# A change to a kernel

A Trainium2 kernel in raw Bass. Each change is traced through the code before it is run; then its result is given, and at the end why.

## The inputs

From the reference program:

~~~python
kernel_name = 'mk_xattn_ffn_d2_seqx_r8_2e4a65'
~~~

The reference program's inputs, by name, type and shape:

~~~text
x: float32 [16, 128, 128]
ctx_768: float32 [16, 128, 96]
L0_xattn_wq: float32 [128, 128]
L0_xattn_bq: float32 [128]
L0_xattn_wk: float32 [96, 128]
L0_xattn_bk: float32 [128]
L0_xattn_wv: float32 [96, 128]
L0_xattn_bv: float32 [128]
L0_xattn_wo: float32 [128, 128]
L0_xattn_bo: float32 [128]
L0_ffn_gate_w: float32 [8, 128]
L0_ffn_We: float32 [8, 128, 128]
L1_xattn_Wq: float32 [128, 1024]
L1_xattn_Wk: float32 [96, 1024]
L1_xattn_Wv: float32 [96, 1024]
L1_xattn_Wo: float32 [1024, 128]
L1_xattn_bo: float32 [128]
L1_xattn_q_down: float32 [128, 32]
L1_xattn_q_up: float32 [32, 1024]
L1_xattn_q_alpha: float32 [1]
L1_xattn_k_down: float32 [96, 32]
L1_xattn_k_up: float32 [32, 1024]
L1_xattn_k_alpha: float32 [1]
L1_xattn_v_down: float32 [96, 32]
L1_xattn_v_up: float32 [32, 1024]
L1_xattn_v_alpha: float32 [1]
L1_xattn_o_down: float32 [1024, 32]
L1_xattn_o_up: float32 [32, 128]
L1_xattn_o_alpha: float32 [1]
L1_xattn_Wk_ipa: float32 [96, 1024]
L1_xattn_Wv_ipa: float32 [96, 1024]
L1_ffn_router_w1: float32 [128, 128]
L1_ffn_router_w2: float32 [128, 16]
L1_ffn_w1: float32 [16, 128, 256]
L1_ffn_w2: float32 [16, 128, 256]
L1_ffn_w3: float32 [16, 256, 128]
~~~

## The kernel

This version passes the check below. Parts that the changes do not touch are left out, as marked.

~~~python
from contextlib import ExitStack
import concourse.bass as bass
from concourse import mybir
F32 = mybir.dt.float32
BF16 = mybir.dt.bfloat16
I32 = mybir.dt.int32
ALU = mybir.AluOpType
ACT = mybir.ActivationFunctionType
X = mybir.AxisListType.X
B, S, D = 16, 128, 128
C = 96
H = 16
D0 = D // H
D1 = 64
ID = H * D1
RANK = 32
IPA = 4
ORG = S - IPA
E0 = 8
E1, F1 = 16, 256
EG = E1 // 4
CAP = 32
EPS = 1e-5
CH = 4
NCH = H // CH
BANK = 512
def named(make, prefix, names):
    return type(prefix, (), {name: make(f"{prefix}_{name}") for name in names.split()})
def after(eng, sem, value):
    if not isinstance(value, int) or value >= 1:
        eng.wait_ge(sem, value)
def there(b):
    return not isinstance(b, int) or 0 <= b < B
def there_expert(e):
    return not isinstance(e, int) or e < E1
def pipelined(eng, body, before_last=None):
    for b in (-1, 0, 1):
        body(b, b % 2)
    with eng.Fori(0, (B - 4) // 2) as i:
        body(i * 2 + 2, 0)
        body(i * 2 + 3, 1)
    for b in (B - 2, B - 1, B):
        if b == B - 1 and before_last:
            before_last()
        body(b, b % 2)
def by_pairs(eng, body):
    with eng.Fori(0, B // 2) as i:
        body(i * 2, 0)
        body(i * 2 + 1, 1)
def build_program(nc, T, out):
    with ExitStack() as ctx:
        def sb(name, shape, dt=F32):
            return ctx.enter_context(nc.sbuf_tensor(name, shape, dt))
        def sem(name):
            return ctx.enter_context(nc.semaphore(name))
        bank = [ctx.enter_context(nc.psum_tensor(f"bank{n}", [128, BANK], F32)) for n in range(8)]
        MAXB = bank[0]
        SCB = bank[1:3]
        OB = bank[3:5]
        PB = bank[5:7]
        TB = bank[7]
        def blocks(b_, rows=128):
            return b_[0:rows, :].rearrange("p (g n) -> p g n", g=CH)
# ... lines 64 to 74 left out
            def __init__(self, name, size):
                self.tile, self.size = sb(name, [128, size]), size
                self.again()
            def again(self):
                self.at = 0
# ... lines 80 to 96 left out
        ctx_in = sb("ctx_in", [128, 2, C])
        xn = sb("xn", [128, 2, D])
# ... lines 99 to 101 left out
        q_bf = sb("q_bf", [128, 2, 128], BF16)
        kT = wide.take([128, 2, H, S])
        x_bf = sb("x_bf", [128, 2, 128], BF16)
        k_bf = late.take([128, 2, H, 128], BF16)
        qm = early.take([128, 2, H, 128])
        km_bf = early.take([128, 2, H, 128], BF16)
# ... lines 108 to 111 left out
        hmask = sb("hmask", [128, H])
# ... lines 113 to 169 left out
        wq1T, ipa_v_rows = oT[:, 0, :, :], oT[:, 1, :, :]
        wk1T = kT[:, 1, 0:8, 0:C]
        ipa_kT, ipa_vT = (kT[:, 0, 8 * n:8 * n + 8, :].rearrange("p c (b t j) -> p c b t j", b=B, t=2) for n in (0, 1))
        early.again()
        rw1 = early.take([D, D])
# ... lines 175 to 187 left out
        oh_bf = late.take([128, 2, EG, 128], BF16)
        late.at = late_mark
        sg = late.take([128, 2, 512])
        xT4, hT4 = pT, oT
        oh = kT
        wide.again()
        ohw = wide.take([128, B, EG, 128])
        probs = sb("probs", [128, 2, 128])
        ex_max = sb("ex_max", [128, 2, 1])
        ex_sum = sb("ex_sum", [128, 2, 1])
        top = sb("top", [128, 2, CAP])
        top_at = sb("top_at", [128, 2, CAP], mybir.dt.uint32)
        top_at_f = sb("top_at_f", [128, 2, CAP])
        slot_at = sb("slot_at", [128, B, EG])
        slot_w = sb("slot_w", [128, B, EG])
        ipa_v_dram = nc.dram_tensor("ipa_v_scratch", (B, 2 * IPA, 8, D), F32, kind="Internal").ap()
        block = ctx.enter_context(nc.Block())
        made = named(sem, "made", "consts ident pick hmask vm ones")
        got = named(sem, "got", "x0 x ctx0 ctx attn0 ffn0 attn1 ipa route stored")
        ln = named(sem, "ln", "stats mv veps rstd")
        phase_end = sem("phase_end")
        A = named(sem, "a", "ctx_in xn tr xc_T qk qm km v q_sb k_sb v_sb q_bf k_bf smax maxed negT negT_sb "
                            "score exp pv rsum o oTr oT_sb proj x_new stats")
        F = named(sem, "f", "gate_tr gateT lower xn tr xT logit step ex slot y ys0 ys1 ysum x_new stats")
        W = named(sem, "w", "turned downT alpha zeros made taken out back")
        Z = named(sem, "z", "ctx_in xn tr xc_T x_bf k0 k1 k2 k3 v0 v1 k0_sb k1_sb k2_sb k3_sb v0_sb v1_sb k_bf "
                            "smax maxed negT negT_sb score exp pv rsum o oTr0 oTr1 oT_sb proj x_new stats "
                            "ipa_score ipa_step ipa_sub ipa_exp ipa_p ipa_turn ipa_pT")
        R = named(sem, "r", "wide count xn tr xT hid h logit step ex turned slot")
        G = named(sem, "g", "xn row turned oh got xg")
        X1 = named(sem, "x", "w0 w1 w2 w3 gv silu h eo eo_act eo_dve")
        w_in = (X1.w0, X1.w1, X1.w2, X1.w3)
        Y = named(sem, "y", "sum x_new stored")
        FOLDS = 19
        def fold_bank(s):
            return OB[s] if s < 2 else bank[(6, 7, 0, 5)[(s - 2) % 4]]
        def engines_meet(eng, n):
            eng.drain().then_inc(phase_end, 1)
            eng.wait_ge(phase_end, 5 * n)
        def act_exp(act, Z, keys, width, b, j):
            act.wait_ge(Z.score, b * NCH + j + 1)
            after(act, Z.pv, b * NCH + j - 1)
            act.activation(pT[0:keys, j % 2, :, :], blocks(SCB[j % 2], keys), ACT.Exp,
                           scale=float(width) ** -0.5).then_inc(Z.exp, 1)
        def dve_max(dve, Z, f, j, column, keys):
            dve.wait_ge(Z.smax, f * NCH + j + 1)
            after(dve, Z.negT, f)
            dve.tensor_reduce(negmax[:, column:column + CH], blocks(MAXB)[:, :, 0:keys], X, ALU.max,
                              negate=True).then_inc(Z.maxed, 1)
        def dve_negmaxT(dve, Z, f, uf, to):
            dve.wait_ge(Z.negT, f + 1)
            dve.tensor_copy(negmaxT[0:H, uf, :], to[0:H, 0:128]).then_inc(Z.negT_sb, 1)
        def dve_xn(dve, Z, b, u):
            dve.tensor_scalar(xn[:, u, :], x_all[:, b, :], mv[:, b, 0:1], rstd[:, b, :],
                              ALU.subtract, ALU.mult).then_inc(Z.xn, 1)
        def dve_residual(dve, Z, t, add):
            dve.tensor_tensor(x_all[:, t, :], add, x_all[:, t, :], ALU.add).then_inc(Z.x_new, 1)
            dve.wait_ge(Z.x_new, t + 1)
        def dve_stats(dve, Z, t):
            dve.bn_stats(stats[:, t, :], x_all[:, t, :]).then_inc(Z.stats, 1)
        def pe_transpose_in(pe, Z, to, f, uf, freed):
            pe.wait_ge(Z.xn, f + 1)
            pe.wait_ge(Z.ctx_in, f + 1)
            after(pe, Z.v_sb, freed)
            pe.transpose(to[:, 0:128], xn[:, uf, :], ident[:, :])
            pe.transpose(to[0:C, 128:256], ctx_in[:, uf, :], ident[:, :]).then_inc(Z.tr, 1)
        def act_transposed_in(act, Z, of, f, uf):
            act.wait_ge(Z.tr, f + 1)
            act.activation(xT[:, uf, :], of[:, 0:128], ACT.Copy).then_inc(Z.xc_T, 1)
            act.activation(cT[:, uf, :], of[0:C, 128:256], ACT.Copy).then_inc(Z.xc_T, 1)
        def pool_ctx(pool, Z, b, u):
            after(pool, Z.tr, b - 1)
            pool.tensor_copy(ctx_in[:, u, :], ctx_all[:, b, :]).then_inc(Z.ctx_in, 1)
        def experts(eng, first, body):
            first(0, 0, 0)
            with eng.Fori(0, EG - 1) as i:
                for q in range(4):
                    body(i * 4 + q, i, q)
            for q in range(4):
                body(E1 - 4 + q, EG - 1, q)
        def rw2_of(b):
            return rw2_wide[:, 128 * (b % 8):128 * (b % 8) + 128]
        def eo_got(q, half, n):
            return bank[4 + 2 * (q % 2) + half][32 * n:32 * n + 32, 0:2 * D].rearrange("p (k d) -> p k d", k=2)
        def eo_rows(g, q, half, n):
            return eo_all[32 * q:32 * q + 32, :, :, :].rearrange("p (h k n) g d -> p h n g k d", h=2, k=2)[:, half, n, g, :, :]
        @block.sync
        def _(sp):
            def load(first, end, x_done, ctx_done):
                sp.dma_start(x_all[:, first:end, :], T["x"][first:end, :, :].rearrange("b s d -> s b d")).then_inc(x_done, 16)
                sp.dma_start(ctx_all[:, first:end, :], T["ctx_768"][first:end, :, :].rearrange("b s c -> s b c"))\
                    .then_inc(ctx_done, 16)
# ... lines 280 to 284 left out
            sp.dma_start(wv0[:, :], T["L0_xattn_wv"]).then_inc(got.attn0, 16)
            sp.dma_start(bv0[:, :], T["L0_xattn_bv"].rearrange("(a n) -> a n", a=1).broadcast_to((128, D))).then_inc(got.attn0, 16)
            sp.dma_start(wo0[0:64, :, :], T["L0_xattn_wo"].rearrange("(a p) n -> p a n", a=2)).then_inc(got.attn0, 16)
            sp.dma_start(wo0[64:65, 1, :], T["L0_xattn_bo"].rearrange("(a n) -> a n", a=1)).then_inc(got.attn0, 16)
# ... lines 289 to 294 left out
            sp.dma_start(ipa_v[H * IPA:H * IPA + 1, :, :], T["L1_xattn_bo"].rearrange("(a b n) -> a b n", a=1, b=1)
                         .broadcast_to((1, B, D))).then_inc(got.attn1, 16)
            for n, name in enumerate("qkvo"):
                sp.dma_start(alpha[:, n:n + 1], T[f"L1_xattn_{name}_alpha"].rearrange("(a n) -> a n", a=1)
                             .broadcast_to((128, 1))).then_inc(got.attn1, 16)
            for n, (name, rows) in enumerate((("q", D), ("k", C), ("v", C))):
                sp.dma_start(down[0:rows, n, :], T[f"L1_xattn_{name}_down"]).then_inc(got.attn1, 16)
                sp.dma_start(up[:, n, :], T[f"L1_xattn_{name}_up"]).then_inc(got.attn1, 16)
            sp.dma_start(down_o[:, :, :], T["L1_xattn_o_down"].rearrange("(c p) r -> p c r", p=128)).then_inc(got.attn1, 16)
            sp.dma_start(up_o[:, :], T["L1_xattn_o_up"]).then_inc(got.attn1, 16)
            sp.dma_start(ctx_ipa[:, :], T["ctx_768"][:, ORG:S, :].rearrange("b j c -> b j c")).then_inc(got.attn1, 16)
            sp.dma_start(wki[:, :], T["L1_xattn_Wk_ipa"]).then_inc(got.attn1, 16)
            sp.dma_start(wvi[:, :], T["L1_xattn_Wv_ipa"]).then_inc(got.attn1, 16)
# ... lines 308 to 317 left out
            def expert_weights(e, q):
                for slot, w in ((ew1, "L1_ffn_w1"), (ew2, "L1_ffn_w2")):
                    sp.dma_start(slot[:, q, :], T[w][e, :, :]).then_inc(w_in[q], 16)
                sp.dma_start(ew3[:, q, :, :], T["L1_ffn_w3"].rearrange("e (c p) n -> e p c n", p=128)[e, :, :, :])\
                    .then_inc(w_in[q], 16)
# ... lines 323 to 336 left out
        def _(pool):
# ... lines 338 to 341 left out
            for m in (ident, ident_bf):
                pool.affine_select(out=m[:, :], in_=m[:, :], compare_op=ALU.not_equal, fill=1.0, base=0,
                                   pattern=[[-1, 128]], channel_multiplier=1).then_inc(made.ident, 1)
            pool.memset(hmask[:, :], 1.0).then_inc(made.hmask, 1)
            for base, way in ((0, 1), (D0 - 1, -1)):
                pool.wait_ge(made.hmask, 1 if way == 1 else 2)
                pool.affine_select(out=hmask[:, :], in_=hmask[:, :], compare_op=ALU.is_ge, fill=0.0, base=base,
                                   pattern=[[-D0 * way, H]], channel_multiplier=way).then_inc(made.hmask, 1)
            pool.memset(negmax[:, :], 0.0).then_inc(made.consts, 1)
            def rstds(n, first, end):
                pool.wait_ge(ln.veps, 2 * n - 1 if first == 0 else 2 * n)
                pool.tensor_tensor(rstd[:, first:end, 0], veps[:, first:end], minus_half[:, first:end], ALU.pow)\
                    .then_inc(ln.rstd, 1)
            pool.wait_ge(got.ctx0, 16)
            pool_ctx(pool, A, 0, 0)
            pool_ctx(pool, A, 1, 1)
            rstds(1, 0, 2)
            pool.memset(pick[:, :, :], 0.0).then_inc(made.pick, 1)
            pool.wait_ge(made.pick, 1)
            pool.affine_select(out=pick[:, :, :], in_=pick[:, :, :], compare_op=ALU.not_equal, fill=1.0,
                               base=0, pattern=[[-1, H], [0, 128]], channel_multiplier=1).then_inc(made.pick, 1)
            rstds(1, 2, B)
            pool.wait_ge(got.ctx, 16)
            def body(b, u):
                if there(b + 2) and not (isinstance(b, int) and b == -1):
                    pool_ctx(pool, A, b + 2, u)
            pipelined(pool, body)
            rstds(2, 0, B - 2)
            rstds(2, B - 2, B)
            engines_meet(pool, 1)
            pool.memset(ipa_kT, 0.0).then_inc(W.zeros, 1)
            pool.memset(ipa_vT, 0.0).then_inc(W.zeros, 1)
            pool.memset(lower[:, :, :], 1.0).then_inc(F.lower, 1)
            pool.wait_ge(F.lower, 1)
            pool.affine_select(out=lower[:, :, :], in_=lower[:, :, :], compare_op=ALU.is_ge, fill=0.0, base=-1,
                               pattern=[[1, E0], [-1, E0]], channel_multiplier=0).then_inc(F.lower, 1)
            pool.wait_ge(W.made, 19)
            pool.memset(v1[:, :, :, D1:D1 + 1], 1.0)
            rstds(3, 0, B - 2)
            rstds(3, B - 2, B)
            engines_meet(pool, 2)
            def body(b, u):
                f, uf = b + 1, 1 - u
                if isinstance(b, int) and b == -1:
                    pool_ctx(pool, Z, 0, 0)
                    pool_ctx(pool, Z, 1, 1)
                if there(b + 2) and not (isinstance(b, int) and b == -1):
                    pool_ctx(pool, Z, b + 2, u)
            pipelined(pool, body)
# ... lines 391 to 396 left out
            pool.tensor_copy(rw2_wide[:, :].rearrange("p (b n) -> p b n", b=8)[:, :, 0:E1],
                             rw2[:, :].unsqueeze(1).broadcast_to((D, 8, E1))).then_inc(R.wide, 1)
            rstds(4, 0, B - 2)
            rstds(4, B - 2, B)
            engines_meet(pool, 3)
            def body(b, u):
                pool.wait_ge(R.tr, 4)
                after(pool, G.got, b - 1)
                pool.tensor_copy(xn[:, u, :], xn_all[:, b, :]).then_inc(G.xn, 1)
            body(0, 0)
            body(1, 1)
# ... lines 408 to 413 left out
        def _(dve):
# ... lines 415 to 419 left out
            def variances(stats_done, n, first, end):
                dve.wait_ge(stats_done, end)
                for b in range(first, end):
                    dve.bn_aggr(mv[:, b, :], stats[:, b, :]).then_inc(ln.mv, 1)
                dve.wait_ge(ln.mv, (n - 1) * B + end)
                dve.tensor_scalar(veps[:, first:end], mv[:, first:end, 1], EPS, None, ALU.add).then_inc(ln.veps, 1)
            def first_statistics(first, end, loaded):
                dve.wait_ge(loaded, 16)
                for b in range(first, end):
                    dve_stats(dve, ln, b)
                variances(ln.stats, 1, first, end)
            first_statistics(0, 2, got.x0)
            dve.wait_ge(ln.rstd, 1)
            dve_xn(dve, A, 0, 0)
            dve.wait_ge(got.attn0, 16 * 8)
            dve.wait_ge(made.consts, 2)
            dve.wait_ge(made.hmask, 3)
            def norm(t, ut):
                dve.wait_ge(A.pv, t * NCH + NCH)
                dve.reciprocal(rsum0[:, ut, :, :], OB[ut][64:128, 0:256].rearrange("p (a n) -> p a n", a=2))\
                    .then_inc(A.rsum, 1)
                dve.wait_ge(A.rsum, t + 1)
                dve.tensor_tensor(o0T[0:64, ut, :, :], OB[ut][0:64, 0:256].rearrange("p (a n) -> p a n", a=2),
                                  rsum0[:, ut, :, :], ALU.mult).then_inc(A.o, 1)
            def body(b, u):
                f, t, uo = b + 1, b - 1, 1 - u
                if isinstance(b, int) and b == 0:
                    first_statistics(2, B, got.x)
                if there(t):
                    norm(t, uo)
                if there(f):
                    dve.wait_ge(A.q_sb, f + 1)
                    dve.tensor_tensor(qm[:, uo, :, :], qT[:, uo, :].unsqueeze(1).broadcast_to((128, H, 128)),
                                      hmask[:, :].unsqueeze(2).broadcast_to((128, H, 128)), ALU.mult)\
                        .then_inc(A.qm, 1)
                    dve.wait_ge(A.v, f + 1)
                    dve.tensor_tensor(vm[:, uo, :, :, 0:D0],
                                      PB[1][:, 0:D].rearrange("p (a h d) -> p a h d", a=2, h=8),
                                      bv0[:, :].rearrange("p (a h d) -> p a h d", a=2, h=8), ALU.add)\
                        .then_inc(A.v_sb, 1)
                if there(t):
                    dve.wait_ge(A.proj, t + 1)
                    dve_residual(dve, A, t, TB[:, 0:D])
                if there(f):
                    dve_max(dve, A, f, 0, 0, S)
                if there(t):
                    dve_stats(dve, A, t)
                if there(f):
                    for j in range(1, NCH):
                        dve_max(dve, A, f, j, CH * j, S)
                    dve_negmaxT(dve, A, f, uo, TB)
                if isinstance(b, int) and b == 0:
                    dve.wait_ge(ln.rstd, 2)
                if there(b + 2):
                    dve_xn(dve, A, b + 2, u)
            pipelined(dve, body, lambda: variances(A.stats, 2, 0, B - 2))
            variances(A.stats, 2, B - 2, B)
            engines_meet(dve, 1)
            dve.wait_ge(F.gate_tr, 1)
            dve.tensor_copy(gateT[:, :], TB[:, 0:E0]).then_inc(F.gateT, 1)
            dve.wait_ge(F.lower, 2)
            for b in range(B):
                if b in (0, B - 2):
                    dve.wait_ge(ln.rstd, 3 if b == 0 else 4)
                dve.tensor_scalar(xn0[:, b, :], x_all[:, b, :], mv[:, b, 0:1], rstd[:, b, :],
                                  ALU.subtract, ALU.mult).then_inc(F.xn, 1)
            steps = 0
            def step(ins):
                nonlocal steps
                steps += 1
                ins.then_inc(F.step, 1)
                dve.wait_ge(F.step, steps)
            each, pairs = (128, B, E0), (128, B, E0, E0)
            dve.wait_ge(F.logit, 4)
            step(dve.tensor_copy(lg[:, :, :], PB[0][:, 0:B * E0].rearrange("p (b e) -> p b e", b=B)))
            step(dve.tensor_reduce(top0[:, :], lg[:, :, :], X, ALU.max))
            step(dve.tensor_tensor(ew[:, :, :], lg[:, :, :], top0[:, :].unsqueeze(2).broadcast_to(each), ALU.subtract))
            mine = lg[:, :, :].unsqueeze(3).broadcast_to(pairs)
            other = lg[:, :, :].unsqueeze(2).broadcast_to(pairs)
            step(dve.tensor_tensor(tie[:, :, :, :], other, mine, ALU.is_ge))
            step(dve.tensor_tensor(tie[:, :, :, :], tie[:, :, :, :], lower[:, :, :].unsqueeze(1).broadcast_to(pairs),
                                   ALU.mult))
            step(dve.tensor_tensor(beat[:, :, :, :], other, mine, ALU.is_gt))
            step(dve.tensor_tensor(beat[:, :, :, :], beat[:, :, :, :], tie[:, :, :, :], ALU.max))
            step(dve.tensor_reduce(nbeat[:, :, :], beat[:, :, :, :], X, ALU.add))
            dve.wait_ge(F.ex, 1)
            step(dve.scalar_tensor_tensor(ew[:, :, :], nbeat[:, :, :], 1.5, ew[:, :, :], ALU.is_lt, ALU.mult))
            step(dve.tensor_reduce(wsum[:, :], ew[:, :, :], X, ALU.add))
            step(dve.reciprocal(wsum[:, :], wsum[:, :]))
            step(dve.tensor_tensor(ffn_w[:, :, :], ew[:, :, :], wsum[:, :].unsqueeze(2).broadcast_to(each), ALU.mult))
            def body(b, u):
                t, half = b - 1, E0 // 2
                if there(b):
                    dve.wait_ge(F.y, b + 1)
                    dve.tensor_tensor(ys[:, u, half:E0, :], blocks((SCB, OB)[u][1]),
                                      ffn_w[:, b, half:E0].unsqueeze(2).broadcast_to((128, half, D)), ALU.mult)\
                        .then_inc(F.ys1, 1)
                if there(t):
                    dve.wait_ge(F.ysum, t + 1)
                    dve_residual(dve, F, t, ysum[:, 1 - u, :])
                if there(b):
                    dve.wait_ge(F.ys1, b + 1)
                    dve.wait_ge(F.ys0, 4 * b + 4)
                    dve.tensor_reduce(ysum[:, u, :], ys[:, u, :, :].rearrange("p e d -> p d e"), X, ALU.add)\
                        .then_inc(F.ysum, 1)
                if there(t):
                    dve_stats(dve, F, t)
# ... lines 527 to 536 left out
            engines_meet(dve, 2)
            dve.wait_ge(ln.rstd, 6)
            dve_xn(dve, Z, 0, 0)
            def norm(b, u, j):
                dve.wait_ge(Z.pv, b * NCH + j + 1)
                got_o = OB[j % 2][:, 0:CH * (D1 + 1)].rearrange("p (h d) -> p h d", h=CH)
                sums = rsum[:, u, CH * j:CH * j + CH]
                dve.reciprocal(sums, got_o[:, :, D1]).then_inc(Z.rsum, 1)
                dve.wait_ge(Z.rsum, b * NCH + j + 1)
                dve.tensor_tensor(o[:, u, CH * D1 * j:CH * D1 * (j + 1)].rearrange("p (h d) -> p h d", h=CH),
                                  got_o[:, :, 0:D1], sums.unsqueeze(2).broadcast_to((128, CH, D1)), ALU.mult)\
                    .then_inc(Z.o, 1)
            def ipa_scores(f, uf):
                dve.wait_ge(Z.ipa_score, f + 1)
                sc = TB[:, 0:H * IPA].rearrange("p (h j) -> p h j", h=H)
                dve.tensor_reduce(ipa_max[:, uf, :], sc, X, ALU.max).then_inc(Z.ipa_step, 1)
                dve.wait_ge(Z.ipa_step, f * 3 + 1)
                dve.tensor_tensor(ipa_s[:, uf, :, :], sc, ipa_max[:, uf, :].unsqueeze(2).broadcast_to((128, H, IPA)),
                                  ALU.subtract).then_inc(Z.ipa_sub, 1)
            def ipa_norm(f, uf):
                dve.wait_ge(Z.ipa_exp, f + 1)
                dve.tensor_reduce(ipa_sum[:, uf, :], ipa_s[:, uf, :, :], X, ALU.add).then_inc(Z.ipa_step, 1)
                dve.wait_ge(Z.ipa_step, f * 3 + 2)
                dve.reciprocal(ipa_sum[:, uf, :], ipa_sum[:, uf, :]).then_inc(Z.ipa_step, 1)
                dve.wait_ge(Z.ipa_step, f * 3 + 3)
                dve.tensor_tensor(ipa_s[:, uf, :, :], ipa_s[:, uf, :, :],
                                  ipa_sum[:, uf, :].unsqueeze(2).broadcast_to((128, H, IPA)), ALU.mult)\
                    .then_inc(Z.ipa_p, 1)
            def body(b, u):
                f, t, uo = b + 1, b - 1, 1 - u
                if there(t):
                    norm(t, uo, 3)
                if there(f):
                    ipa_scores(f, uo)
                    dve.wait_ge(Z.k0, f + 1)
                    dve.tensor_copy(kT[:, uo, 0:4, 0:ORG], blocks(PB[0])[:, :, 0:ORG]).then_inc(Z.k0_sb, 1)
                if there(b):
                    norm(b, u, 0)
                if there(f):
                    dve.wait_ge(Z.k2, f + 1)
                    dve.tensor_copy(kT[:, uo, 8:12, 0:ORG], blocks(PB[0])[:, :, 0:ORG]).then_inc(Z.k2_sb, 1)
                    ipa_norm(f, uo)
                if there(t):
                    dve.wait_ge(Z.proj, t + 1)
                    dve_residual(dve, Z, t, TB[:, 0:D])
                if there(f):
                    dve_max(dve, Z, f, 0, 0, ORG)
                if there(t):
                    dve_stats(dve, Z, t)
                if there(f):
                    dve.wait_ge(Z.v0, f + 1)
                    dve.tensor_copy(v1[0:ORG, uo, 0:8, 0:D1], PB[0][0:ORG, :].rearrange("p (h d) -> p h d", h=8))\
                        .then_inc(Z.v0_sb, 1)
                if there(b):
                    norm(b, u, 1)
                if there(f):
                    dve_max(dve, Z, f, 1, CH, ORG)
                    dve_max(dve, Z, f, 2, 2 * CH, ORG)
                    dve.wait_ge(Z.ipa_turn, f + 1)
                    dve.tensor_copy(ipa_pT[0:H * IPA, uo, :], TB[0:H * IPA, 0:128]).then_inc(Z.ipa_pT, 1)
                if there(b):
                    norm(b, u, 2)
                if there(f):
                    dve_max(dve, Z, f, 3, 3 * CH, ORG)
                    dve_negmaxT(dve, Z, f, uo, MAXB)
                if there(b + 2):
                    dve_xn(dve, Z, b + 2, u)
            pipelined(dve, body, lambda: variances(Z.stats, 4, 0, B - 2))
            variances(Z.stats, 4, B - 2, B)
            engines_meet(dve, 3)
            for b in range(B):
                if b in (0, B - 2):
                    dve.wait_ge(ln.rstd, 7 if b == 0 else 8)
                dve.tensor_scalar(xn_all[:, b, :], x_all[:, b, :], mv[:, b, 0:1], rstd[:, b, :],
                                  ALU.subtract, ALU.mult).then_inc(R.xn, 1)
            steps = 0
            def ready():
                nonlocal steps
                after(dve, R.step, steps - 1)
                steps += 1
            for t in range(2):
                dve.wait_ge(R.logit, t + 1)
                ready()
                dve.tensor_reduce(ex_max[:, t, :], bank[4 + t][:, 0:128], X, ALU.max, negate=True).then_inc(R.step, 1)
            for t in range(2):
                dve.wait_ge(R.ex, t + 1)
                ready()
                dve.tensor_reduce(ex_sum[:, t, :], probs[:, t, :], X, ALU.add).then_inc(R.step, 1)
# ... lines 625 to 627 left out
            for t in range(2):
                ready()
                dve.tensor_scalar(probs[:, t, :], probs[:, t, :], ex_sum[:, t, :], None, ALU.mult).then_inc(R.step, 1)
            for n in range(CAP // 8):
                eight = slice(8 * n, 8 * n + 8)
# ... lines 633 to 654 left out
            for t in range(2):
                ready()
                dve.tensor_scalar(top[:, t, :], top[:, t, :], ex_sum[:, t, :], None, ALU.mult).then_inc(R.step, 1)
            for t in range(2):
                dve.wait_ge(R.turned, t + 1)
# ... lines 660 to 665 left out
            def body(b, u):
                after(dve, G.turned, b - 1)
                for g in range(EG):
                    ins = dve.tensor_scalar(oh_bf[:, u, g, :], count[:, :], slot_at[:, b, g:g + 1], None, ALU.is_equal)
                ins.then_inc(G.row, 1)
# ... lines 671 to 676 left out
            def gated(e, g, q):
                for c in range(2):
                    dve.wait_ge(X1.silu, 2 * e + c + 1)
                    dve.tensor_tensor(hs[:, q % 2, c, :], sg[:, c, :], bank[2 * c + 1][:, :], ALU.mult)\
                        .then_inc(X1.h, 1)
            def body(e, g, q):
                if there_expert(e + 1):
                    gated(e + 1, g, q + 1)
                for k in range(EG):
                    dve.tensor_scalar(ohw[:, e, k, :], count[:, :], slot_at[:, e, k:k + 1],
                                      slot_w[:, e, k:k + 1], ALU.is_equal, ALU.mult)
                dve.wait_ge(X1.eo, e + 1)
                for n in range(4):
                    ins = dve.tensor_copy(eo_rows(g, q, 1, n), eo_got(q, 1, n))
                ins.then_inc(X1.eo_dve, 1)
# ... lines 692 to 698 left out
                    dve.tensor_tensor(x_all[:, b, :], bank[u][:, 0:D], x_all[:, b, :], ALU.add).then_inc(Y.x_new, 1)
        @block.scalar
        def _(act):
            act.preload_act_table(ACT.Exp)
            act.wait_ge(got.attn0, 16 * 8)
            act.wait_ge(made.hmask, 3)
            def body(b, u):
                f, uf = b + 1, 1 - u
                if there(f):
                    act_transposed_in(act, A, PB[1], f, uf)
                if there(b):
                    act_exp(act, A, S, D0, b, 0)
                if there(f):
                    act.wait_ge(A.qk, f + 1)
                    act.activation(qT[:, uf, :], PB[0][:, 0:128], ACT.Identity, bias=bq0[:, :])\
                        .then_inc(A.q_sb, 1)
                    act.activation(q_bf[:, uf, :], PB[0][:, 0:128], ACT.Identity, bias=bq0[:, :])\
                        .then_inc(A.q_bf, 1)
                    act.activation(kT[:, uf, 0, :], PB[0][:, 128:256], ACT.Identity, bias=bk0[:, :])\
                        .then_inc(A.k_sb, 1)
                    act.wait_ge(A.k_sb, f + 1)
                    for h in range(H):
                        if h == 8 and there(b):
                            act_exp(act, A, S, D0, b, 1)
                        ins = act.activation(km_bf[:, uf, h, :], kT[:, uf, 0, :], ACT.Copy, scale=hmask[:, h:h + 1])
                        if h % CH == CH - 1:
                            ins.then_inc(A.km, 1)
                elif there(b):
                    act_exp(act, A, S, D0, b, 1)
                if there(b):
                    act_exp(act, A, S, D0, b, 2)
                    act_exp(act, A, S, D0, b, 3)
            pipelined(act, body)
            engines_meet(act, 1)
            act.wait_ge(got.attn1, 16 * 20)
            act.activation(alpha[:, :], alpha[:, :], ACT.Copy, scale=1.0 / RANK).then_inc(W.alpha, 1)
            act.wait_ge(W.alpha, 1)
            act.wait_ge(W.turned, 3)
            for n, rows in enumerate((D, C, C)):
                act.activation(downT[:, n, 0:rows], blocks(PB[0], RANK)[:, n, 0:rows], ACT.Copy,
                               scale=alpha[0:RANK, n:n + 1]).then_inc(W.downT, 1)
            for n in range(2):
                act.activation(downT[:, 3 + 4 * n:7 + 4 * n, :], blocks(SCB[n], RANK), ACT.Copy,
                               scale=alpha[0:RANK, 3:4]).then_inc(W.downT, 1)
# ... lines 743 to 775 left out
            for n in range(4):
                act.wait_ge(F.tr, n + 1)
                act.activation(xT0[:, 4 * n:4 * n + 4, :], blocks((TB, MAXB)[n % 2]), ACT.Copy).then_inc(F.xT, 1)
            act.wait_ge(F.step, 3)
# ... lines 780 to 793 left out
            def body(b, u):
                f, t, uo = b + 1, b - 1, 1 - u
                if there(f):
                    act_transposed_in(act, Z, TB, f, uo)
                    act.wait_ge(Z.xc_T, 2 * f + 1)
                    act.activation(x_bf[:, uo, :], xT[:, uo, :], ACT.Copy).then_inc(Z.x_bf, 1)
                if there(b):
                    act_exp(act, Z, ORG, D1, b, 0)
                if there(t):
                    for half, done in enumerate((Z.oTr0, Z.oTr1)):
                        act.wait_ge(done, t + 1)
                        act.activation(oT[:, uo, 4 * half:4 * half + 4, :], blocks(PB[half]), ACT.Copy)\
                            .then_inc(Z.oT_sb, 1)
                if there(b):
                    act_exp(act, Z, ORG, D1, b, 1)
                if there(f):
                    act.wait_ge(Z.ipa_sub, f + 1)
                    act.activation(ipa_s[:, uo, :, :], ipa_s[:, uo, :, :], ACT.Exp, scale=D1 ** -0.5)\
                        .then_inc(Z.ipa_exp, 1)
                    for n, (done, copied, other) in enumerate(((Z.k1, Z.k1_sb, Z.k0_sb), (Z.k3, Z.k3_sb, Z.k2_sb))):
                        act.wait_ge(done, f + 1)
                        act.activation(kT[:, uo, 8 * n + 4:8 * n + 8, 0:ORG], blocks(PB[1])[:, :, 0:ORG], ACT.Copy)\
                            .then_inc(copied, 1)
                        act.wait_ge(other, f + 1)
                        act.wait_ge(copied, f + 1)
                        after(act, Z.smax, (f - 1) * NCH)
                        act.activation(k_bf[:, uo, 8 * n:8 * n + 8, 0:ORG], kT[:, uo, 8 * n:8 * n + 8, 0:ORG], ACT.Copy)\
                            .then_inc(Z.k_bf, 1)
                if there(b):
                    act_exp(act, Z, ORG, D1, b, 2)
                if there(f):
                    act.wait_ge(Z.v1, f + 1)
                    act.activation(v1[0:ORG, uo, 8:16, 0:D1], PB[1][0:ORG, :].rearrange("p (h d) -> p h d", h=8),
                                   ACT.Copy).then_inc(Z.v1_sb, 1)
                if there(b):
                    act_exp(act, Z, ORG, D1, b, 3)
# ... lines 830 to 832 left out
            for n in range(4):
                act.wait_ge(R.tr, n + 1)
                act.activation(xT4[:, n % 2, :, :], blocks(bank[n % 2]), ACT.Copy).then_inc(R.xT, 1)
                act.wait_ge(R.hid, n + 1)
# ... lines 837 to 840 left out
            def body(b, u):
                t = b - 1
                if there(b):
                    act.wait_ge(G.turned, b + 1)
                    after(act, G.got, b - 1)
                    act.activation(oh[:, u, 0:4, 0:128], blocks(bank[u]), ACT.Copy).then_inc(G.oh, 1)
                if there(t):
                    act.wait_ge(G.got, t + 1)
                    act.activation(xgT[:, t, :, :], bank[2 + (1 - u)][:, :].rearrange("p (e s) -> p e s", e=E1), ACT.Copy)\
                        .then_inc(G.xg, 1)
# ... lines 851 to 858 left out
            def silus(e, g, q):
                for c in range(2):
                    act.wait_ge(X1.gv, 2 * e + c + 1)
                    after(act, X1.h, 2 * e + c - 1)
                    act.activation(sg[:, c, :], bank[2 * c][:, :], ACT.Silu).then_inc(X1.silu, 1)
            def body(e, g, q):
                if there_expert(e + 1):
                    silus(e + 1, g, q + 1)
                act.wait_ge(X1.eo, e + 1)
                for n in range(4):
                    ins = act.activation(eo_rows(g, q, 0, n), eo_got(q, 0, n), ACT.Copy)
                ins.then_inc(X1.eo_act, 1)
            act.drain().then_inc(X1.eo_act, 2)
            experts(act, silus, body)
            engines_meet(act, 5)
        @block.tensor
        def _(pe):
            pe.wait_ge(made.ident, 4)
            pe.wait_ge(made.ones, 2)
            pe.wait_ge(got.attn0, 16 * 8)
            def maxima(f, uf, j):
                pe.wait_ge(A.km, f * NCH + j + 1)
                after(pe, A.maxed, f * NCH + j)
                pe.matmul(blocks(MAXB), q_bf[:, uf, :], km_bf[:, uf, CH * j:CH * j + CH, :],
                          start=True, stop=True).then_inc(A.smax, 1)
            def scores(b, u, j):
                if isinstance(b, int) and b == 0:
                    pe.wait_ge(made.pick, 2)
                if j == 0:
                    pe.wait_ge(A.negT_sb, b + 1)
                    pe.wait_ge(A.qm, b + 1)
                    pe.wait_ge(A.k_sb, b + 1)
                after(pe, A.exp, b * NCH + j - 1)
                for g in range(CH):
                    h = CH * j + g
                    to = blocks(SCB[j % 2])[:, g, :]
                    pe.matmul(to, pick[0:H, h, :], negmaxT[0:H, u, :], start=True, stop=False)
                    mm = pe.matmul(to, kT[:, u, 0, :], qm[:, u, h, :], start=False, stop=True)
                mm.then_inc(A.score, 1)
            def values(b, u, j):
                pe.wait_ge(A.exp, b * NCH + j + 1)
                if isinstance(b, int) and b == 0:
                    pe.wait_ge(made.vm, 2)
                if j == 0:
                    pe.wait_ge(A.v_sb, b + 1)
                    after(pe, A.o, b - 1)
                half = j // 2
                for g in range(CH):
                    h = CH * (j % 2) + g
                    own = vm[:, u, half, :, :].rearrange("p h c -> p (h c)")[:, 128 * h:128 * h + 128]
                    mm = pe.matmul(OB[u][:, half * 128:half * 128 + 128], own, pT[:, j % 2, g, :],
                                   start=(h == 0), stop=(h == 7))
                mm.then_inc(A.pv, 1)
            def body(b, u):
                f, t, uo = b + 1, b - 1, 1 - u
                if there(f):
                    pe_transpose_in(pe, A, PB[1], f, uo, f)
                if there(b):
                    scores(b, u, 0)
                if there(f):
                    pe.wait_ge(A.xc_T, 2 * f + 2)
                    after(pe, A.km, f * NCH)
                    pe.matmul(PB[0][:, 0:128], wq0[:, :], xT[:, uo, :], start=True, stop=True)
                    pe.matmul(PB[0][:, 128:256], wk0[:, :], cT[:, uo, :], start=True, stop=True).then_inc(A.qk, 1)
                    pe.matmul(PB[1][:, 0:D], cT[:, uo, :], wv0[:, :], start=True, stop=True).then_inc(A.v, 1)
                if there(b):
                    scores(b, u, 1)
                if there(t):
                    pe.wait_ge(A.o, t + 1)
                    if there(f):
                        after(pe, A.negT_sb, f)
                    pe.matmul(TB[:, 0:D], o0T[0:64, uo, 0, :], wo0[0:64, 0, :], start=True, stop=False)
                    pe.matmul(TB[:, 0:D], o0T[:, uo, 1, :], wo0[:, 1, :], start=False, stop=True).then_inc(A.proj, 1)
                if there(b):
                    values(b, u, 0)
                if there(f):
                    maxima(f, uo, 0)
                if there(b):
                    scores(b, u, 2)
                if there(f):
                    maxima(f, uo, 1)
                if there(b):
                    values(b, u, 1)
                if there(f):
                    maxima(f, uo, 2)
                if there(b):
                    scores(b, u, 3)
                if there(f):
                    maxima(f, uo, 3)
                if there(b):
                    values(b, u, 2)
                if there(f):
                    after(pe, A.x_new, f - 1)
                    pe.wait_ge(A.maxed, f * NCH + NCH)
                    pe.matmul(TB[0:H, 0:128], negmax[:, 0:H], ident_bf[:, :], start=True, stop=True)\
                        .then_inc(A.negT, 1)
                if there(b):
                    values(b, u, 3)
# ... lines 957 to 968 left out
            def turned_weights(n, w, part, rows, to):
                for c in range(4):
                    block_c = slice(128 * (4 * n + c), 128 * (4 * n + c) + 128)
                    pe.matmul(to[:, rows * c:rows * c + rows], w[:, block_c], ident[0:rows, 0:rows], start=True, stop=False)
                    mm = pe.matmul(to[:, rows * c:rows * c + rows], up[:, part, block_c], downT[:, part, 0:rows],
                                   start=False, stop=True)
                return mm
# ... lines 976 to 1020 left out
            def logits(n):
                pe.wait_ge(F.xT, n + 1)
                for b in range(4 * n, 4 * n + 4):
                    mm = pe.matmul(PB[0][:, E0 * b:E0 * b + E0], xT0[:, b, :], gateT[:, :], start=True, stop=True)
                mm.then_inc(F.logit, 1)
            for n in range(4):
                pe.wait_ge(F.xn, 4 * n + 4)
                after(pe, F.xT, n - 1)
                for k in range(4):
                    mm = pe.transpose(blocks((TB, MAXB)[n % 2])[:, k, :], xn0[:, 4 * n + k, :], ident[:, :])
                mm.then_inc(F.tr, 1)
                if n >= 1:
                    logits(n - 1)
# ... lines 1034 to 1049 left out
            engines_meet(pe, 2)
            def maxima(f, uf, j):
                if j == 0:
                    pe.wait_ge(Z.x_bf, f + 1)
                pe.wait_ge(Z.k_bf, 2 * f + 1 + j // 2)
                after(pe, Z.maxed, f * NCH + j)
                pe.matmul(blocks(MAXB)[:, :, 0:ORG], x_bf[:, uf, :], k_bf[:, uf, CH * j:CH * j + CH, 0:ORG],
                          start=True, stop=True).then_inc(Z.smax, 1)
            def scores(b, u, j):
                if j == 0:
                    for s in (Z.negT_sb, Z.k0_sb, Z.k1_sb, Z.k2_sb, Z.k3_sb):
                        pe.wait_ge(s, b + 1)
                after(pe, Z.exp, b * NCH + j - 1)
                for g in range(CH):
                    h = CH * j + g
                    to = blocks(SCB[j % 2], ORG)[:, g, :]
                    pe.matmul(to, pick[0:H, h, 0:ORG], negmaxT[0:H, u, :], start=True, stop=False)
                    mm = pe.matmul(to, kT[:, u, h, 0:ORG], xT[:, u, :], start=False, stop=True)
                mm.then_inc(Z.score, 1)
            def values(b, u, j):
                pe.wait_ge(Z.exp, b * NCH + j + 1)
                if j == 0:
                    pe.wait_ge(Z.v0_sb, b + 1)
                    pe.wait_ge(Z.v1_sb, b + 1)
                after(pe, Z.o, b * NCH + j - 1)
                for g in range(CH):
                    mm = pe.matmul(OB[j % 2][:, (D1 + 1) * g:(D1 + 1) * (g + 1)], pT[0:ORG, j % 2, g, :],
                                   v1[0:ORG, u, CH * j + g, :], start=True, stop=True)
                mm.then_inc(Z.pv, 1)
            def keys(n, uf, f, done, freed_by):
                after(pe, *freed_by)
                for g in range(CH):
                    mm = pe.matmul(blocks(PB[n % 2])[:, g, 0:ORG], mT[:, CH * n + g, :], cT[:, uf, 0:ORG],
                                   start=True, stop=True)
                mm.then_inc(done, 1)
            def body(b, u):
                f, t, uo = b + 1, b - 1, 1 - u
                if there(f):
                    pe.wait_ge(Z.xn, f + 1)
                    pe.wait_ge(Z.ctx_in, f + 1)
                    after(pe, Z.ipa_pT, f)
                    pe.transpose(TB[:, 0:128], xn[:, uo, :], ident[:, :])
                    pe.transpose(TB[0:C, 128:256], ctx_in[:, uo, :], ident[:, :]).then_inc(Z.tr, 1)
                if there(b):
                    scores(b, u, 0)
                if there(t):
                    pe.wait_ge(Z.o, t * NCH + NCH)
                    pe.wait_ge(Z.v0_sb, t + 2) if there(b) else None
                    pe.wait_ge(Z.v1_sb, t + 2) if there(b) else None
                    for half, done in enumerate((Z.oTr0, Z.oTr1)):
                        for c in range(4):
# ... lines 1101 to 1105 left out
                if there(f):
                    pe.wait_ge(Z.xc_T, 2 * f + 2)
                    pe.matmul(TB[:, 0:H * IPA], xT[:, uo, :], ipa_k[:, f, :], start=True, stop=True)\
                        .then_inc(Z.ipa_score, 1)
# ... lines 1110 to 1153 left out
                if there(f):
                    pe.wait_ge(Z.maxed, f * NCH + NCH)
                    pe.matmul(MAXB[0:H, 0:128], negmax[:, 0:H], ident_bf[:, :], start=True, stop=True).then_inc(Z.negT, 1)
            pipelined(pe, body)
            engines_meet(pe, 3)
            pe.wait_ge(R.wide, 2)
            def turn(n):
                pe.wait_ge(R.xn, 4 * n + 4)
                after(pe, R.xT, n - 1)
                for k in range(4):
                    mm = pe.transpose(blocks(bank[n % 2])[:, k, :], xn_all[:, 4 * n + k, :], ident[:, :])
                mm.then_inc(R.tr, 1)
            turn(0)
            for n in range(4):
# ... lines 1168 to 1187 left out
            def body(b, u):
                t = b - 1
                if there(b):
                    pe.wait_ge(G.row, b + 1)
                    after(pe, G.oh, b - 1)
                    for g in range(EG):
                        mm = pe.matmul(blocks(bank[u])[:, g, :], oh_bf[:, u, g, :], ident_bf[:, :],
                                       start=True, stop=True)
                    mm.then_inc(G.turned, 1)
                if there(t):
                    pe.wait_ge(G.oh, t + 1)
                    pe.wait_ge(G.xn, t + 1)
                    after(pe, G.xg, t - 1)
                    pe.matmul(bank[2 + (1 - u)][:, :], xn[:, 1 - u, :], oh[:, 1 - u, 0:4, 0:128], start=True, stop=True)\
                        .then_inc(G.got, 1)
# ... lines 1203 to 1209 left out
            def inner(e, g, q):
                pe.wait_ge(w_in[q % 4], 48 * (g + q // 4 + 1))
                for c in range(2):
                    after(pe, X1.h, 2 * e + c - 1)
                    for n, w in enumerate((ew1, ew2)):
                        mm = pe.matmul(bank[2 * c + n][:, :], w[:, q % 4, 128 * c:128 * c + 128], xgT[:, :, e, :],
                                       start=True, stop=True)
                    mm.then_inc(X1.gv, 1)
            def body(e, g, q):
                if there_expert(e + 1):
                    inner(e + 1, g, q + 1)
                pe.wait_ge(X1.h, 2 * e + 2)
                pe.wait_ge(X1.eo_act, e + 1)
                pe.wait_ge(X1.eo_dve, e + 1)
                for k in range(4):
                    for c in range(2):
                        mm = pe.matmul(bank[4 + 2 * (q % 2) + k // 2][:, D * (k % 2):D * (k % 2) + D],
                                       hs[:, q % 2, c, 128 * k:128 * k + 128], ew3[:, q % 4, c, :],
                                       start=(c == 0), stop=(c == 1))
                mm.then_inc(X1.eo, 1)
# ... lines 1230 to 1237 left out
def kernel(**inputs):
# ... lines 1239 to 1243 left out
    for name, value in inputs.items():
        a = _np.ascontiguousarray(value)
        arrays[f"in_{name}_dram"] = a
        tensors[name] = nc.dram_tensor(f"in_{name}_dram", a.shape, mybir.dt.from_np(a.dtype), kind="ExternalInput").ap()
    out = nc.dram_tensor("out_0_dram", (B, S, D), F32, kind="ExternalOutput").ap()
# ... lines 1249 to 1252 left out
~~~

## The check

Each version is built for the chip and then run in the instruction-level simulator with its race detector on. The run must end, and the outputs must be finite and agree with the reference within bounds. A version can fail by a data race, a semaphore race, a deadlock, NaN or inf, wrong values, a read of memory that it has not written, or a refusal by the build. The simulator fills memory that was never written with NaN and refuses most reads of bytes that still belong to an earlier tile. The race detector takes semaphore waits and drains, with what follows from them, as order. Queue order serves between TensorE's matmuls and transposes, except in the row-tile case below; on another engine it does not order a compute instruction's write after an earlier compute instruction's read, whatever the distance. It also counts as data races, when nothing orders them, two engines on one PSUM bank and 32-partition quadrant, reads included; two matmuls from different row tiles of one tiling mode into one bank and quadrant; and two Pool instructions in which different Q7 cores both read or both write the same 16 partitions, the cores being counted from each operand's start partition. A wait on an engine's compute instruction covers its earlier compute instructions. Most reads of SBUF or PSUM bytes last written under another tensor's name are refused, padding included.

## Change 1, to the kernel above

~~~diff
--- before.py
+++ after.py
@@ -206,7 +206,7 @@
         got = named(sem, "got", "x0 x ctx0 ctx attn0 ffn0 attn1 ipa route stored")
         ln = named(sem, "ln", "stats mv veps rstd")
         phase_end = sem("phase_end")
-        A = named(sem, "a", "ctx_in xn tr xc_T qk qm km v q_sb k_sb v_sb q_bf k_bf smax maxed negT negT_sb "
+        A = named(sem, "a", "ctx_in xn tr xc_T qk qm km km_pool v q_sb k_sb v_sb q_bf k_bf smax maxed negT negT_sb "
                             "score exp pv rsum o oTr oT_sb proj x_new stats")
         F = named(sem, "f", "gate_tr gateT lower xn tr xT logit step ex slot y ys0 ys1 ysum x_new stats")
         W = named(sem, "w", "turned downT alpha zeros made taken out back")
@@ -360,9 +360,18 @@
             pool.wait_ge(made.pick, 1)
             pool.affine_select(out=pick[:, :, :], in_=pick[:, :, :], compare_op=ALU.not_equal, fill=1.0,
                                base=0, pattern=[[-1, H], [0, 128]], channel_multiplier=1).then_inc(made.pick, 1)
-            rstds(1, 2, B)
-            pool.wait_ge(got.ctx, 16)
             def body(b, u):
+                f, uf = b + 1, 1 - u
+                if isinstance(b, int) and b == 0:
+                    rstds(1, 2, B)
+                    pool.wait_ge(got.ctx, 16)
+                if there(f):
+                    pool.wait_ge(A.k_sb, f + 1)
+                    after(pool, A.smax, (f - 1) * NCH)
+                    half = (128, H // 2, 128)
+                    pool.tensor_tensor(km_bf[:, uf, H // 2:H, :], kT[:, uf, 0, :].unsqueeze(1).broadcast_to(half),
+                                       hmask[:, H // 2:H].unsqueeze(2).broadcast_to(half), ALU.mult)\
+                        .then_inc(A.km_pool, 1)
                 if there(b + 2) and not (isinstance(b, int) and b == -1):
                     pool_ctx(pool, A, b + 2, u)
             pipelined(pool, body)
@@ -457,21 +466,21 @@
                                       PB[1][:, 0:D].rearrange("p (a h d) -> p a h d", a=2, h=8),
                                       bv0[:, :].rearrange("p (a h d) -> p a h d", a=2, h=8), ALU.add)\
                         .then_inc(A.v_sb, 1)
-                if there(t):
-                    dve.wait_ge(A.proj, t + 1)
-                    dve_residual(dve, A, t, TB[:, 0:D])
-                if there(f):
-                    dve_max(dve, A, f, 0, 0, S)
-                if there(t):
-                    dve_stats(dve, A, t)
-                if there(f):
-                    for j in range(1, NCH):
-                        dve_max(dve, A, f, j, CH * j, S)
-                    dve_negmaxT(dve, A, f, uo, TB)
                 if isinstance(b, int) and b == 0:
                     dve.wait_ge(ln.rstd, 2)
                 if there(b + 2):
                     dve_xn(dve, A, b + 2, u)
+                if there(t):
+                    dve.wait_ge(A.proj, t + 1)
+                    dve_residual(dve, A, t, TB[:, 0:D])
+                if there(f):
+                    dve_max(dve, A, f, 0, 0, S)
+                if there(t):
+                    dve_stats(dve, A, t)
+                if there(f):
+                    for j in range(1, NCH):
+                        dve_max(dve, A, f, j, CH * j, S)
+                    dve_negmaxT(dve, A, f, uo, TB)
             pipelined(dve, body, lambda: variances(A.stats, 2, 0, B - 2))
             variances(A.stats, 2, B - 2, B)
             engines_meet(dve, 1)
@@ -589,18 +598,18 @@
                         .then_inc(Z.v0_sb, 1)
                 if there(b):
                     norm(b, u, 1)
+                if there(b + 2):
+                    dve_xn(dve, Z, b + 2, u)
                 if there(f):
                     dve_max(dve, Z, f, 1, CH, ORG)
                     dve_max(dve, Z, f, 2, 2 * CH, ORG)
                     dve.wait_ge(Z.ipa_turn, f + 1)
                     dve.tensor_copy(ipa_pT[0:H * IPA, uo, :], TB[0:H * IPA, 0:128]).then_inc(Z.ipa_pT, 1)
+                    dve_max(dve, Z, f, 3, 3 * CH, ORG)
                 if there(b):
                     norm(b, u, 2)
                 if there(f):
-                    dve_max(dve, Z, f, 3, 3 * CH, ORG)
                     dve_negmaxT(dve, Z, f, uo, MAXB)
-                if there(b + 2):
-                    dve_xn(dve, Z, b + 2, u)
             pipelined(dve, body, lambda: variances(Z.stats, 4, 0, B - 2))
             variances(Z.stats, 4, B - 2, B)
             engines_meet(dve, 3)
@@ -717,8 +726,8 @@
                     act.activation(kT[:, uf, 0, :], PB[0][:, 128:256], ACT.Identity, bias=bk0[:, :])\
                         .then_inc(A.k_sb, 1)
                     act.wait_ge(A.k_sb, f + 1)
-                    for h in range(H):
-                        if h == 8 and there(b):
+                    for h in range(H // 2):
+                        if h == 4 and there(b):
                             act_exp(act, A, S, D0, b, 1)
                         ins = act.activation(km_bf[:, uf, h, :], kT[:, uf, 0, :], ACT.Copy, scale=hmask[:, h:h + 1])
                         if h % CH == CH - 1:
@@ -877,7 +886,10 @@
             pe.wait_ge(made.ones, 2)
             pe.wait_ge(got.attn0, 16 * 8)
             def maxima(f, uf, j):
-                pe.wait_ge(A.km, f * NCH + j + 1)
+                if j < 2:
+                    pe.wait_ge(A.km, 2 * f + j + 1)
+                else:
+                    pe.wait_ge(A.km_pool, f + 1)
                 after(pe, A.maxed, f * NCH + j)
                 pe.matmul(blocks(MAXB), q_bf[:, uf, :], km_bf[:, uf, CH * j:CH * j + CH, :],
                           start=True, stop=True).then_inc(A.smax, 1)
@@ -917,7 +929,7 @@
                     scores(b, u, 0)
                 if there(f):
                     pe.wait_ge(A.xc_T, 2 * f + 2)
-                    after(pe, A.km, f * NCH)
+                    after(pe, A.km, 2 * f)
                     pe.matmul(PB[0][:, 0:128], wq0[:, :], xT[:, uo, :], start=True, stop=True)
                     pe.matmul(PB[0][:, 128:256], wk0[:, :], cT[:, uo, :], start=True, stop=True).then_inc(A.qk, 1)
                     pe.matmul(PB[1][:, 0:D], cT[:, uo, :], wv0[:, :], start=True, stop=True).then_inc(A.v, 1)
~~~

### Trace

1. The hunks, in order.
 - The A group gains the semaphore `km_pool`.
 - Pool, first attention: `rstds(1, 2, B)` and the `got.ctx` wait move into the b=0 trip. Each trip with an f gains a `tensor_tensor` writing `km_bf[:, uf, 8:16, :]` from `kT[:, uf, 0, :]` and `hmask`.
 - DVE, first attention: `dve_xn(b + 2)` and its `ln.rstd` wait move ahead of the residual, the maxima and `dve_negmaxT`.
 - DVE, second attention: `dve_xn` moves after `norm(b, u, 1)`, and `dve_max` of j=3 moves ahead of `norm(b, u, 2)`.
 - ACT: the mask loop shrinks to heads 0..7, with `act_exp(b, 1)` at h==4.
 - PE: `maxima` waits `A.km` at 2f+j+1 for j<2 and `A.km_pool` at f+1 otherwise. The guard on PB[0] becomes `after(pe, A.km, 2 * f)`.

2. Semaphore space. Counting the printed names: made 6, got 10, ln 4, phase_end 1, A 28, F 16, W 8, Z 40, R 12, G 6, X1 12, Y 3. That is 146, below the 256 the Trainium skill's overview states.

3. Legality of the Pool operation. Both inputs are views of shape (128, 8, 128): `kT` with a zero step on heads, `hmask[:, 8:16]` with a zero step on columns. The output is bf16 SBUF of the same shape. All operands start at partition 0 and none is in PSUM, so each Q7 core stays in its own 16 partitions. The product is k times 0 or 1, rounded to bf16, as ACT computed it.

4. Who writes the Pool inputs first? `kT[:, uf, 0, :]` comes from ACT with `A.k_sb`, and Pool waits `A.k_sb` f+1: for f=0, 1; for f=9, 10; for f=15, 16. `hmask` was written by Pool itself, whose own waits on `made.hmask` reach only 2 of 3. Does anything order the last `affine_select` before the new read? ACT does `act.wait_ge(made.hmask, 3)` before its body, and `A.k_sb` follows on ACT, so the k_sb wait carries that order.

5. Overwriting `km_bf`. f=0 and f=1 use slots 0 and 1; `(f - 1) * NCH` gives -4 and 0, so nothing is waited on. f=2 returns to slot 0 and waits `A.smax` 4, which is all four maxima of f=0. f=9 waits 32, the end of f=7. f=15 waits 56, the end of f=13. ACT writes heads 0..7 of f after `A.qk` f+1. PE issues that matmul in trip f-1, after the maxima of f-2 in trip f-3, and a wait on PE covers its earlier instructions. Halves 0..7 and 8..15 do not overlap. The slot is safe from both writers.

6. Overwriting `kT` while Pool reads it. ACT rewrites slot uf for f+2 after `A.qk` f+3. PE issues that matmul in trip f+1, having passed `pe.wait_ge(A.km_pool, f + 1)` in trip f-1. So Pool's read of f has finished before ACT's write of f+2.

7. PE counts. ACT increments `A.km` at h=3 and h=7, twice per f. For f=0, j=0 waits 1 and j=1 waits 2; for f=7, 15 and 16; for f=15, 31 and 32, the total. `q_bf` is covered by the j=0 wait, since ACT writes it before the masked keys. The PB[0] guard 2f means both increments of f-1, which follow `q_sb`, `q_bf` and `k_sb`, the reads of PB[0]. Only ACT increments km and only Pool increments km_pool.

8. Startup cycle? Pool at b=-1 waits k_sb 1. That needs qk 1, tr 1, ctx_in 1 (issued before) and xn 1, which needs `ln.rstd` 1, also issued before the loop. PE then gets km_pool 1 and DVE finishes its first maxima. DVE at b=0 computes statistics for 2..15, giving veps 2, before any wait on the loop. Pool at b=0 waits veps 2 and gives rstd 2, which DVE awaits only after v_sb 2. v 2 needs xn 2, made by DVE in trip -1, and ctx_in 2. Pool's ctx 2 is copied in trip 0, after `got.ctx`. No loop closes.

9. Steady state. In Pool trip b=5, km of f=6 waits k_sb 7 and smax 20, then ctx 7 waits tr 6. k_sb 7 needs only tr 7, hence ctx_in 7, which was made in Pool trip 4. At h==4 ACT waits score(b,1). PE issues that right after the qk and v matmuls, whose km guard is for f-1, so it needs nothing ACT holds back. `act_exp(b,1)` also wants pv 4b, from trip b-1. Progress holds.

10. `dve_xn` in the first attention. It writes xn slot u for b+2, last read by the transpose of b. Earlier in the same trip DVE waited `A.q_sb` f+1 = b+2, which follows the transposes of b+1 and so of b. b=13 makes xn 15; b=14 makes none. Its reads of `mv` precede the second variances: those wait `A.stats` 14, and stats of t=13 is issued in trip 14, after xn 15. `rstd` is rewritten by Pool only after a veps wait later than that.

11. `dve_xn` in the second attention. DVE has waited `Z.ipa_score` f+1 in the same trip, which comes after PE's transpose of f. So slot u, read by the transpose of b, is free. `x_all[b + 2]` is not touched by the residual of t.

12. `dve_max` j=3 ahead of `norm(b, u, 2)`: could PE need that norm before issuing maxima 3? Part of PE's trip (1110 to 1153) is left out. By the printed `values`, values(b,2) wants o 4b+1 and values(b,3) wants 4b+2, both reached by norm 1. Only values(b+1,0), in the next trip, wants 4b+3. ACT's exps wait score and pv, not o. maxima 3 wants maxed 4f+3, already issued. The norms keep their order 0, 1, 2, 3, so the rsum counts stand. `dve_negmaxT` still follows the fourth max.

13. Phase end. Pool's last product, f=15, is issued in trip 14, and `engines_meet` drains Pool before the first attention's buffers are reused.

14. Weighing. No race, miscount or cycle appeared. The riskiest new access is Pool's read of `kT` against ACT's rewrite two trips later, closed by `pe.wait_ge(A.km_pool, f + 1)` followed by ACT's `A.qk` wait. The residual risk is the unseen PE order in the second attention. The forecast is that the version passes.

Verdict before the run: it passes the check (chance of passing: 88 in 100).

### Result

The version passed the check.

## Why change 1 passed

A near version deadlocked:

~~~text
DeadlockException: Deadlock detected!
simulate(): machine quiescent with 30 timeline(s) still parked — deadlock:
  core 0 I-2099: parked on SemWait { wait: SyncWait { sync_type: semaphore, id: 123, ant_name: Some("a_tr"), wait_mode: sem_ge_imm, wait_value: Some(2), wait_reg: None }, receive_overhead_ns: 8 }
  core 0 I-227: parked on SemWait { wait: SyncWait { sync_type: semaphore, id: 118, ant_name: Some("ln_veps"), wait_mode: sem_ge_imm, wait_value: Some(2), wait_reg: None }, receive_overhead_ns: 35 }
[cut]
~~~

From that version to this one:

~~~diff
--- before.py
+++ after.py
@@ -361,8 +361,9 @@
             pool.affine_select(out=pick[:, :, :], in_=pick[:, :, :], compare_op=ALU.not_equal, fill=1.0,
                                base=0, pattern=[[-1, H], [0, 128]], channel_multiplier=1).then_inc(made.pick, 1)
-            rstds(1, 2, B)
-            pool.wait_ge(got.ctx, 16)
             def body(b, u):
                 f, uf = b + 1, 1 - u
+                if isinstance(b, int) and b == 0:
+                    rstds(1, 2, B)
+                    pool.wait_ge(got.ctx, 16)
                 if there(f):
                     pool.wait_ge(A.k_sb, f + 1)
~~~

The easiest place to break is startup, because Pool now produces something that DVE's trip b=-1 needs. In that trip DVE takes all four maxima of f=0. The third needs PE's `maxima` with j=2, which waits `pe.wait_ge(A.km_pool, f + 1)`, value 1. DVE raises `ln.veps` to 2 only afterwards, in trip b=0, through `first_statistics(2, B, got.x)`.

The near version kept `rstds(1, 2, B)` ahead of the loop. Pool then waits for `ln_veps` 2 before it can give `km_pool` 1: Pool waits on DVE, DVE on PE's third maximum, PE on Pool. The message prints the `ln_veps` wait at value 2 (I-227). The `a_tr` wait at value 2 (I-2099) is likely ACT, already in trip b=0, since PE cannot reach the transposes of f=1.

Here `if isinstance(b, int) and b == 0:` places that call after Pool's first product. Pool's trip -1 needs only `k_sb` 1, which rests on `ctx_in` and `rstd` increments issued before the loop. DVE awaits `ln.rstd` 2 only after making `veps` 2. The earlier kernel could keep the call ahead of the loop because ACT made all masked keys and both first `ctx_in` copies came before it. The rule comes from the code's waits and the message.

The trace in hindsight. Step 8 decided it: it walked the startup chain through `km_pool` 1, `veps` 2 and `rstd` 2. Step 14 ranked the `kT` rewrite as the riskiest access instead, while the near run shows that startup order was the fragile point.

Step 2, "X1 12" and "That is 146": the string holds 10 names, so the total is 144, still below 256.

Step 12, "Only values(b+1,0), in the next trip, wants 4b+3": PE also has `pe.wait_ge(Z.o, t * NCH + NCH)`, which is 4b+4 in that next trip, and `values(b+1,1)` wants 4b+4. Neither holds back maxima 3 of the current trip.

Step 9, "k_sb 7 needs only tr 7": PE's `A.qk` 7 also stands behind `A.km` 12 and, in queue order, behind `scores(5, u, 0)`, which waits `A.negT_sb` 6, `A.qm` 6, `A.k_sb` 6 and `A.exp` 19. All of these are made in trip 4, so the step's conclusion stands.

Step 12 rested partly on left-out PE lines; the pass settles that doubt for the simulator. A chip run is not run.

To carry over. When an engine is given new work that other engines need in a pipeline's first trip, check every wait that the engine meets before that work against increments the others make only in a later trip.
